# A change to a kernel

A Trainium2 kernel in raw Bass. Each change is traced through the code before it is run; then its result is given, and at the end why.

## The inputs

The reference program's inputs, by name, type and shape:

~~~text
L0_attn_x: float32 [16, 256, 128]
L0_attn_phazor_init_re: float32 [128]
L0_attn_phazor_init_im: float32 [128]
L0_attn_phazor_angle: float32 [128]
L0_attn_ln_minus_ln_phazor_abs: float32 [128]
L0_attn_last_conv_re: float32 [128]
L0_attn_last_conv_im: float32 [128]
L0_attn_ln_phazor_scale: float32 [128]
L0_ffn_router: float32 [128, 8]
L0_ffn_experts_gate: float32 [8, 128, 64]
L0_ffn_experts_up: float32 [8, 128, 64]
L0_ffn_experts_down: float32 [8, 64, 128]
L0_ffn_shared_gate: float32 [128, 128]
L0_ffn_shared_up: float32 [128, 128]
L0_ffn_shared_down: float32 [128, 128]
L1_attn_gamma: float32 [128]
L1_attn_w_q: float32 [128, 1024]
L1_attn_w_kv: float32 [128, 2048]
L1_attn_null_kv: float32 [16, 4, 64]
L1_attn_q_scale: float32 [64]
L1_attn_k_scale: float32 [64]
L1_attn_w_out: float32 [1024, 128]
L1_ffn_router_w: float32 [128, 4]
L1_ffn_router_b: float32 [4]
L1_ffn_load_balancer: float32 [4]
L1_ffn_sw_w1: float32 [128, 512]
L1_ffn_sw_w3: float32 [128, 512]
L1_ffn_sw_w2: float32 [512, 128]
L1_ffn_me_eq_w: float32 [128, 128]
L1_ffn_me_eq_b: float32 [128]
L1_ffn_me_wv: float32 [128, 128]
L1_ffn_me_bv: float32 [128]
L1_ffn_me_wo: float32 [128, 128]
L1_ffn_me_bo: float32 [128]
L1_ffn_me_c1w: float32 [128, 256]
L1_ffn_me_c1b: float32 [256]
L1_ffn_me_c2w: float32 [256, 128]
L1_ffn_me_c2b: float32 [128]
L1_ffn_ce_syn_w: float32 [128, 128]
L1_ffn_ce_syn_b: float32 [128]
L1_ffn_ce_wv: float32 [128, 128]
L1_ffn_ce_bv: float32 [128]
L1_ffn_ce_wo: float32 [128, 128]
L1_ffn_ce_bo: float32 [128]
L1_ffn_ce_n1g: float32 [128]
L1_ffn_ce_n1b: float32 [128]
L1_ffn_ce_f1w: float32 [128, 256]
L1_ffn_ce_f1b: float32 [256]
L1_ffn_ce_f2w: float32 [256, 128]
L1_ffn_ce_f2b: float32 [128]
L1_ffn_ce_n2g: float32 [128]
L1_ffn_ce_n2b: float32 [128]
L1_ffn_ce_gen_w: float32 [128, 128]
L1_ffn_ce_gen_b: float32 [128]
L1_ffn_ml_w1: float32 [128, 512]
L1_ffn_ml_b1: float32 [512]
L1_ffn_ml_w2: float32 [512, 128]
L1_ffn_ml_b2: float32 [128]
~~~

## The kernel

This version passes the check below. Parts that the changes do not touch are left out, as marked.

~~~python
from contextlib import ExitStack
import numpy as np
from concourse import mybir
F32 = mybir.dt.float32
F32R = mybir.dt.float32r
I32 = mybir.dt.int32
U32 = mybir.dt.uint32
ALU = mybir.AluOpType
ACT = mybir.ActivationFunctionType
AX_X = mybir.AxisListType.X
P = 128
EPS = 1e-5
# ... lines 13 to 119 left out
a_scores.0 f_out.3 a_scores.1 a_mix.0 a_mix.1 a_mix.2 a_scores.2 a_mix.3 a_oT.0 a_scores.3 a_mix.4 a_oT.1 a_mix.5
# ... lines 121 to 124 left out
f_stats.0 f_stats.1 a_ss.0.0 f_apply.0 f_apply.1 a_ss.0.1 a_ss.1.0 a_u.0.0 f_route f_ce a_u.0.1 f_hid.0 f_ce_apply a_ss.1.1 f_hid.1 a_u.1.0
a_u.1.1 a_ss.2.0 f_pick a_ss.2.1 f_hid.2 a_null a_u.2.0 f_ce2 a_ss.3.0 a_u.2.1 a_ss.3.1 f_hid.3 a_u.3.0 a_u.3.1
f_ce2_apply f_out.0 a_nexp f_out.1 f_out.2 a_mix.0 f_out.3 a_mix.1 a_mix.2 a_mix.3 a_mix.4 a_mix.5 a_mix.6 a_mix.7
a_mix.8 a_mix.9 a_mix.10 a_mix.11 a_mix.12 a_mix.13 f_end_stats a_mix.14 a_mix.15 f_end a_o.0 a_o.1 a_end.0 a_end.1
""",
    "ACT": """
a_m.0 a_m.1 f_turn.0 f_turn.1 f_sw.0 f_pick f_me.0 a_t.0 f_sw.1 a_m.2 f_ceT a_v.0 f_sw.2 f_relu.0 f_relu.1 a_t.1 a_m.3 f_sw.3
a_v.1 a_t.2 f_ml.0 f_ml.1 f_ml.2 a_t.3 f_me.1 a_v.2 f_ml.3 f_ce2T a_v.3 a_scores.0 a_nexp a_scores.1 a_scores.2
# ... lines 133 to 136 left out
f_stats.0 f_stats.1 a_ss.0.0 a_ss.0.1 a_ss.1.0 f_ce a_ss.1.1 f_ce_apply a_ss.2.0 a_ss.2.1 a_ss.3.0 a_ss.3.1 f_ce2 f_bias
a_scores.0 a_scores.1 a_scores.2 a_scores.3 a_scores.4 a_scores.5 a_scores.6 a_scores.7 a_keep f_end_stats a_o.0 a_o.1
""",
# ... lines 140 to 157 stand in the diff
    def __init__(self, sem, per):
        self.sem, self.per = sem, per
    def at(self, g, n=None):
        return g * self.per + (self.per if n is None else n)
class Norm:
    def __init__(self, sb, signal, name, more=0, twice=False):
# ... lines 164 to 167 left out
        self.steps = signal(name + "_steps", 13 + more)
        self.rooted = signal(name + "_rooted", 1)
        self.scale, self.add = (1.0 + EPS, EPS * EPS) if twice else (1.0, EPS)
class HalfNorm:
    def __init__(self, sb, signal, name, more=0, twice=False):
        self.six = sb(name + "_six", [P, 4, 6])
        self.mv = sb(name + "_mv", [P, 4, 2])
        self.var = sb(name + "_var", [P, 4])
        self.rstd = sb(name + "_rstd", [P, 4])
        self.steps = [signal(f"{name}_steps{h}", 7 + more) for h in range(2)]
        self.rooted = [signal(f"{name}_rooted{h}", 1) for h in range(2)]
        self.scale, self.add = (1.0 + EPS, EPS * EPS) if twice else (1.0, EPS)
def program(nc, a, out):
    x = a["L0_attn_x"]
    B, L, D = x.shape
    SEQ = 2
    G = B // SEQ
    T = SEQ * L // P
    N = T * P
    H, DH, NULLS = 16, 64, 2
# ... lines 188 to 191 left out
    J1 = I1 // P
    E1 = a["L1_ffn_router_w"].shape[1]
# ... lines 194 to 196 left out
    MID = P // 2 - 1
    STEEP = 2
    LOW = 32
    with ExitStack() as ctx:
        def sb(name, shape, dt=F32):
            return ctx.enter_context(nc.sbuf_tensor(name, shape, dt))
        def sem(name):
            return ctx.enter_context(nc.semaphore(name))
        def signal(name, per):
            return Signal(sem(name), per)
        bank = [ctx.enter_context(nc.psum_tensor(f"bank{i}", [P, 512], F32)) for i in range(8)]
# ... lines 208 to 244 left out
        w_sw1 = sb("w_sw1", [P, I1])
        w_sw3 = sb("w_sw3", [P, I1])
        w_sw2 = sb("w_sw2", [P, J1, P])
        w_me = sb("w_me", [P, 2 * P])
# ... lines 249 to 251 left out
        w_gen = sb("w_gen", [P, P])
        w_ml1 = sb("w_ml1", [P, I1])
        w_ml2 = sb("w_ml2", [P, J1, P])
        b_me = sb("b_me", [P, 2])
        b_f1 = sb("b_f1", [P, 2])
        b_ml = sb("b_ml", [P, J1])
# ... lines 258 to 263 left out
        x1 = sb("x1", [P, T, D])
        x2n = sb("x2n", [P, T, D])
        x2 = sb("x2", [P, T, D])
        x3 = sb("x3", [P, T, D])
        x4 = sb("x4", [P, T, D])
        x4m = sb("x4m", [P, T, D])
        xlT = split_weight("xlT", N)
        xaT = split_weight("xaT", N)
        xmT = sb("xmT", [P, N])
        conv = sb("conv", [P, 4, N])
        tanh1 = sb("tanh1", [P, N])
        tanh0 = sb("tanh0", [P, N])[:]
        ce_rows = sb("ce_rows", [P, T, D])
        ce_T = x4m[:].rearrange("p t d -> p (t d)")
# ... lines 278 to 308 left out
        pick1 = sb("pick1", [P, 2, T, 8])
# ... lines 310 to 317 left out
        hid_sw = [mixed_flat[:, j, :] for j in range(4)]
        hid_me = [mixed_flat[:, 4 + j, :] for j in range(2)]
# ... lines 320 to 326 stand in the diff
                 "nz", "theta", "r", "gate", "gamma", "qs", "ks", "eq_b", "me_bv", "me_bo", "syn_b",
                 "ce_bv", "n1b", "n2b", "n1g", "n2g"]
        col = {n: vec[:, i:i + 1] for i, n in enumerate(vlist)}
# ... lines 330 to 375 left out
        pool_made = sem("pool_made")
# ... lines 377 to 382 left out
        w0_rest = sem("w0_rest")
        w0_made = sem("w0_made")
        alibi_made = sem("alibi_made")
# ... lines 386 to 390 left out
        nk_rooted = sem("nk_rooted")
        raw_made = sem("raw_made")
# ... lines 393 to 398 stand in the diff
        stored = signal("stored", 16)
        n_x = Norm(sb, signal, "n_x")
        n_y = Norm(sb, signal, "n_y", more=1)
        n_l = Norm(sb, signal, "n_l")
        n_d = HalfNorm(sb, signal, "n_d", more=1)
        n_a = HalfNorm(sb, signal, "n_a", twice=True)
        n_o = HalfNorm(sb, signal, "n_o", more=1)
        n_m = HalfNorm(sb, signal, "n_m")
# ... lines 407 to 412 stand in the diff
                for k in range(2 if s[0] == "a_v" else 4)]
        USES = len(ring)
# ... lines 415 to 456 left out
        f_cols = signal("f_cols", 2)
        f_pick = signal("f_pick", 10 + 2 * T)
        f_coefd = signal("f_coefd", 1)
        f_gap = signal("f_gap", 1)
        f_gu = signal("f_gu", J1)
        f_tanh = signal("f_tanh", J1)
        f_hid = signal("f_hid", 2 * J1)
        f_me = signal("f_me", 2)
        f_meg = signal("f_meg", 2)
        f_ml = signal("f_ml", J1)
        f_mlg = signal("f_mlg", J1)
        f_ce = signal("f_ce", 4)
        f_ced = signal("f_ced", 3)
        f_res = signal("f_res", 2)
        f_cec = signal("f_cec", 2)
        f_r = signal("f_r", 2)
# ... lines 473 to 484 stand in the diff
            return slice(2 * h * P, 2 * h * P + 2 * P)
        def rows3(ap):
# ... lines 487 to 489 left out
        POOL_SLOPE = POOL_SEL + 6 + H
        POOL_FILLED = POOL_SLOPE + 8
        ACT_MADE = 17
        block = ctx.enter_context(nc.Block())
        def play(steps, S, **group):
            for name, *rest in S:
                if name.lower() in steps:
                    steps[name.lower()](*([] if name[0] == "s" else [group[name[0]]]), *rest)
        def plan(name, steps):
            play(steps, table(PROLOGUE[name]), e=0, l=0, E=1)
            play(steps, table(FIRST[name]), e=2, l=1, a=0)
            for i in range(1, G - 2):
                play(steps, table(MIDDLE[name]), e=i + 2, l=i + 1, a=i, f=i - 1)
            play(steps, table(LAST_L[name]), l=G - 1, a=G - 2, f=G - 3)
# ... lines 504 to 509 left out
        def first(g):
            return known(g) and g == 0
        xv = x.rearrange("(g s) (b p) d -> g p (s b) d", s=SEQ, p=P)
        ov = out.rearrange("(g s) (b p) d -> g p (s b) d", s=SEQ, p=P)
# ... lines 514 to 553 left out
        def _(sp):
            def load_x(g):
                sp.wait_ge(n_y.steps.sem, n_y.steps.at(g - 1))
                sp.dma_start(xin[:], xv[g]).then_inc(x_loaded.sem, 16)
            def store(g):
                sp.wait_ge(n_f.steps.sem, n_f.steps.at(g))
                sp.dma_start(ov[g], x4[:]).then_inc(stored.sem, 16)
            sp.sem_inc(stored.sem, stored.per)
            sp.sem_inc(x_loaded.sem, x_loaded.per)
            for name, v in (("lnabs", "L0_attn_ln_minus_ln_phazor_abs"), ("scale", "L0_attn_ln_phazor_scale"),
# ... lines 564 to 566 left out
                sp.dma_start(col[name], column(a[v])).then_inc(loaded0, 16)
            for dst, src in loads2:
                sp.dma_start(dst, src, allow_slow_non_contiguous=True).then_inc(loaded2, 16)
            for dst, src in loads3:
                sp.dma_start(dst, src, allow_slow_non_contiguous=True).then_inc(loaded3, 16)
            load_x(1)
            load_x(2)
            for i in range(1, G - 2):
                load_x(i + 2)
# ... lines 576 to 583 stand in the diff
            def made_by(i):
                n[0] += 1
                i.then_inc(pool_made, 1)
# ... lines 587 to 589 left out
            pool.wait_ge(pool_made, n[0])
# ... lines 591 to 593 left out
            def s_sel():
                made_by(pool.memset(sel_f, 0.0))
                for r in range(2):
                    pool.wait_ge(pool_made, n[0])
                    made_by(pool.memset(sel_f[LOW * r:LOW * r + E0, :], 1.0))
                for r in range(2):
                    sel_r = sel_f[LOW * r:LOW * r + E0, :]
                    pool.wait_ge(pool_made, n[0])
                    made_by(pool.affine_select(out=sel_r, in_=sel_r, compare_op=ALU.is_ge, fill=0.0, base=0,
                                               pattern=[[1, HID0]], channel_multiplier=-(HID0 // E0)))
                for r in range(2):
                    sel_r = sel_f[LOW * r:LOW * r + E0, :]
                    pool.wait_ge(pool_made, n[0])
                    made_by(pool.affine_select(out=sel_r, in_=sel_r, compare_op=ALU.is_ge, fill=0.0, base=HID0 // E0 - 1,
                                               pattern=[[-1, HID0]], channel_multiplier=HID0 // E0))
                pool.wait_ge(pool_made, n[0])
# ... lines 610 to 638 left out
            def root(norm):
                def step(g):
                    pool.wait_ge(norm.steps.sem, norm.steps.at(g, 9))
                    pool.tensor_tensor(norm.rstd[:], norm.var[:], minus_half[:, 0:4], ALU.pow).then_inc(norm.rooted.sem, 1)
                return step
            def half_root(norm):
                def step(g, h):
                    pool.wait_ge(norm.steps[h].sem, norm.steps[h].at(g, 5))
                    pool.tensor_tensor(norm.rstd[:, 2 * h:2 * h + 2], norm.var[:, 2 * h:2 * h + 2], minus_half[:, 0:2],
                                       ALU.pow).then_inc(norm.rooted[h].sem, 1)
                return step
# ... lines 650 to 657 left out
            def keep_x2(g):
                for h in range(2):
                    if not first(g):
                        pool.wait_ge(n_o.steps[h].sem, n_o.steps[h].at(g - 1))
                    pool.wait_ge(n_d.steps[h].sem, n_d.steps[h].at(g))
# ... lines 663 to 675 left out
            def ce_residual2(g):
                pool.wait_ge(stored.sem, stored.at(g))
                pool.wait_ge(n_c.steps.sem, n_c.steps.at(g))
                pool.tensor_tensor(ce_res, ce_rows[:], row_g1[:].unsqueeze(1).to_broadcast([P, T, D]), ALU.mult).then_inc(f_res.sem, 1)
                pool.wait_ge(f_res.sem, f_res.at(g, 1))
# ... lines 681 to 690 stand in the diff
                    pool.tensor_tensor(terms[e - 1], row_out[:, e, :].unsqueeze(1).to_broadcast([P, T, D]),
                                       pick1[:, 0, :, e:e + 1].to_broadcast([P, T, D]), ALU.mult).then_inc(f_bias.sem, 1)
                    if e > 1:
                        pool.wait_ge(f_bias.sem, f_bias.at(g, 2 * e - 2))
                        pool.tensor_tensor(mix_bias, mix_bias, terms[e - 1], ALU.add).then_inc(f_bias.sem, 1)
            plan("POOL", {
                "s_sel": s_sel, "s_slopes": s_slopes, "s_fill": s_fill, "s_colb": s_colb, "s_scale": null_norms,
# ... lines 698 to 704 stand in the diff
            n = [0]
            def made_by(i):
                n[0] += 1
# ... lines 708 to 719 left out
            def s_phase():
# ... lines 721 to 724 left out
                act.wait_ge(pool_made, POOL_TIME)
# ... lines 726 to 732 left out
            def s_w0():
# ... lines 734 to 736 left out
                act.activation(w0_down[:], w0_down[:], ACT.Copy, scale=0.5).then_inc(w0_rest, 1)
                act.wait_ge(pool_made, POOL_SEL)
                act.activation(sel[:], sel_f, ACT.Copy).then_inc(w0_rest, 1)
                act.activation(coef0[:], sel_f, ACT.Copy, scale=0.0).then_inc(w0_rest, 1)
            def s_alibi():
                act.wait_ge(pool_made, POOL_SLOPE)
                for dst, hs, i in ((bias_k0[:, 0:STEEP], slice(0, STEEP), 0), (bias_k0b[:], slice(0, STEEP), 1),
                                   (bias_k1[:, 0:STEEP], slice(0, STEEP), 0), (bias_k0[:, STEEP:H], slice(STEEP, H), 2),
                                   (bias_k1[:, STEEP:H], slice(STEEP, H), 3)):
                    act.activation(dst, slope[:, hs], ACT.Copy, scale=zraw[:, i:i + 1]).then_inc(alibi_made, 1)
                for k in range(NULLS):
                    for b in range(2):
                        act.activation(bias_null[:, b::2, 0:STEEP, k], slope[:, 0:STEEP].unsqueeze(1).to_broadcast([P, T // 2, STEEP]), ACT.Copy,
                                       scale=float(k - NULLS - MID - P * b)).then_inc(alibi_made, 1)
                    act.activation(bias_null[:, :, STEEP:H, k], slope[:, STEEP:H].unsqueeze(1).to_broadcast([P, T, H - STEEP]), ACT.Copy,
                                   scale=float(k - NULLS - (P - 1))).then_inc(alibi_made, 1)
            def s_scale():
                act.wait_ge(loaded2, 16 * LOADS2)
                act.activation(w_q_raw, w_q_raw, ACT.Copy, scale=col["gamma"]).then_inc(wq_scaled, 1)
                act.activation(w_kv.hi, w_kv_raw, ACT.Copy, scale=col["gamma"]).then_inc(qkv_rounded, 1)
                act.wait_ge(wq_scaled, 1)
                act.activation(w_q.hi, w_q_raw, ACT.Copy).then_inc(qkv_rounded, 1)
            def s_bias():
                act.wait_ge(loaded3, 16 * LOADS3)
                act.activation(w_sw2[:], w_sw2[:], ACT.Copy, scale=0.5).then_inc(f_scaled, 1)
                act.wait_ge(pe_made, 9)
                act.activation(w_f1[:], w_f1[:], ACT.Copy, scale=col["n1g"]).then_inc(f_scaled, 1)
                act.activation(w_gen[:], w_gen[:], ACT.Copy, scale=col["n2g"]).then_inc(f_scaled, 1)
                act.wait_ge(pool_made, POOL_FILLED)
                act.wait_ge(alibi_made, 11)
                act.wait_ge(w0_rest, 3)
            def s_turn():
                act.wait_ge(pe_made, 1)
                made_by(act.activation(nk_zT, bank[0][:, 0:32], ACT.Copy))
                made_by(act.activation(nv_zT, bank[0][:, 32:64], ACT.Copy))
                for i in range(2):
                    made_by(act.activation(wT[4 + i], bank[0][:, 128 * (i + 1):128 * (i + 2)], ACT.Copy))
# ... lines 774 to 785 left out
            def s_fold3():
                act.wait_ge(pe_made, 8)
                made_by(act.activation(w_me[:], bank[2][:, 0:256], ACT.Copy))
# ... lines 789 to 792 left out
            def exps0(g):
                act.wait_ge(l_pick.sem, l_pick.at(g, 2 + 2 * T))
                act.activation(exp0[:], exp0[:], ACT.Exp).then_inc(l_exp.sem, 1)
            def coef_cols(g):
                act.wait_ge(l_routed.sem, l_routed.at(g, 2))
                act.activation(coef0T.hi, bank[6][0:E0, :], ACT.Copy).then_inc(l_cols.sem, 1)
            def tanh_l(g, j):
                act.wait_ge(l_g.sem, l_g.at(g, j + 1))
                if j:
                    act.wait_ge(l_hg.sem, l_hg.at(g, j))
                act.activation(tanh0, bank[4][:], ACT.Tanh, scale=0.5).then_inc(l_tanh.sem, 1)
# ... lines 804 to 806 left out
            def projected(g, t):
                ahead = 4 if t == 1 else 2
                for k in range(4):
                    if k % ahead == 0:
                        for i in range(k, k + ahead):
                            n = use("m", t, i)
                            act.wait_ge(a_put.sem, a_put.at(g, n + 1))
                            act.activation(unit[:, t % 2, i, :], bank[n % 3][:], ACT.Copy).then_inc(a_took.sem, 1)
                    act.wait_ge(a_took.sem, a_took.at(g, use("m", t, k) + 1))
                    if t:
                        act.wait_ge(a_ss.sem, a_ss.at(g, 4 * (t - 1) + 2 * (k // 2) + 1))
                    elif not first(g):
                        act.wait_ge(a_ss.sem, a_ss.at(g - 1, 4 * (T - 1) + 2 * (k // 2) + 1))
                    act.activation(square[:, k, :], unit[:, t % 2, k, :], ACT.Square).then_inc(a_sq.sem, 1)
            def flat(g, t):
                for k in range(4):
# ... lines 823 to 828 left out
                    else:
                        act.activation(dst, src, ACT.Copy, scale=qk_scale[:]).then_inc(a_took.sem, 1)
# ... lines 831 to 839 left out
            def score_exps(g, c):
                for s in range(2):
# ... lines 842 to 845 left out
                    if h < STEEP:
                        act.activation(probs[h % 4][:, :, 0, :], k0[:, :, 0, :], ACT.Exp, bias=bias_k0[:, h:h + 1], scale=8.0)
                        act.activation(probs[h % 4][:, :, 1, :], k0[:, :, 1, :], ACT.Exp, bias=bias_k0b[:, h:h + 1],
                                       scale=8.0).then_inc(a_exp.sem, 1)
                    else:
                        act.activation(probs[h % 4][:, :, 0:2, :], k0, ACT.Exp, bias=bias_k0[:, h:h + 1],
                                       scale=8.0).then_inc(a_exp.sem, 1)
                    act.wait_ge(a_s.sem, a_s.at(g, 2 * c + 2))
                    act.activation(probs[h % 4][:, :, 2, :], k1, ACT.Exp, bias=bias_k1[:, h:h + 1],
                                   scale=8.0).then_inc(a_exp.sem, 1)
# ... lines 856 to 861 left out
            def f_apply(g, h):
                act.wait_ge(f_turned.sem, f_turned.at(g, h + 1))
                act.activation(xmT[:, half(h)], bank[4 + h][:, half(h)], ACT.Copy).then_inc(f_cols.sem, 1)
            def f_route(g):
                act.wait_ge(f_pick.sem, f_pick.at(g, 3 + 2 * T))
# ... lines 867 to 881 stand in the diff
            def f_relu_(g, j):
                act.wait_ge(f_r.sem, f_r.at(g, j + 1))
                act.activation(hid_relu[j], bank[6 + j][:], ACT.Relu, bias=b_f1[:, j:j + 1]).then_inc(f_relu.sem, 1)
            def f_ce2_apply(g):
                act.wait_ge(f_gT.sem, f_gT.at(g))
                act.activation(ce_T, bank[6][:], ACT.Copy).then_inc(f_cec.sem, 1)
            plan("ACT", {
# ... lines 889 to 893 left out
                "f_turn": f_apply, "f_pick": f_route, "f_sw": f_sw, "f_me": f_me_, "f_ml": f_ml_,
                "f_cet": f_ce_apply, "f_relu": f_relu_, "f_ce2t": f_ce2_apply,
            })
        @block.vector
        def _(dve):
# ... lines 899 to 907 left out
            def s_phase():
# ... lines 909 to 913 left out
                dve.wait_ge(pool_made, POOL_TIME)
# ... lines 915 to 928 left out
                link(V.tensor_scalar(col["gate"], col["r"], -1.0, 1.0, ALU.mult, ALU.add))
# ... lines 930 to 934 left out
                link(V.tensor_scalar(conv_a[:], part_a[:, 0:L], col["gate"], None, ALU.mult))
                link(V.tensor_scalar(part_b[:, 0:L], c0, col["init_im"], None, ALU.mult))
                link(V.scalar_tensor_tensor(out=part_b[:, 0:L], in0=s0, scalar=col["init_re"], in1=part_b[:, 0:L], op0=ALU.mult, op1=ALU.add))
                link(V.tensor_scalar(conv_b[:], part_b[:, 0:L], col["gate"], None, ALU.mult))
# ... lines 939 to 944 left out
                link(V.tensor_scalar(conv_c[:], part_a[:, 0:L], col["gate"], None, ALU.mult))
# ... lines 946 to 1023 left out
            def half_stats(norm, g, h, tile):
                s = norm.steps[h]
                for t in tiles(h):
                    V.bn_stats(norm.six[:, t, :], tile(t)).then_inc(s.sem, 1)
                dve.wait_ge(s.sem, s.at(g, 2))
                dve.sem_inc(dve_passed, 1)
                for t in tiles(h):
                    V.bn_aggr(norm.mv[:, t, :], norm.six[:, t, :]).then_inc(s.sem, 1)
                dve.wait_ge(s.sem, s.at(g, 4))
                V.tensor_scalar(norm.var[:, 2 * h:2 * h + 2], norm.mv[:, 2 * h:2 * h + 2, 1], norm.scale, norm.add,
                                ALU.mult, ALU.add).then_inc(s.sem, 1)
            def half_apply(norm, g, h, dst, tile):
                dve.wait_ge(norm.rooted[h].sem, norm.rooted[h].at(g))
                for t in tiles(h):
                    V.tensor_scalar(dst[:, t, :], tile(t), norm.mv[:, t, 0:1], norm.rstd[:, t:t + 1],
                                    ALU.subtract, ALU.mult).then_inc(norm.steps[h].sem, 1)
            def half_residual(norm, g, h, dst, normed, res):
                dve.wait_ge(norm.steps[h].sem, norm.steps[h].at(g, 7))
                ts = slice(2 * h, 2 * h + 2)
                V.tensor_tensor(dst[:, ts, :], normed[:, ts, :], res[:, ts, :], ALU.add).then_inc(norm.steps[h].sem, 1)
# ... lines 1044 to 1198 left out
            def f_stats(g, h):
                dve.wait_ge(n_o.steps[h].sem, n_o.steps[h].at(g))
                half_stats(n_m, g, h, lambda t: x3[:, t, :])
            def f_apply(g, h):
# ... lines 1203 to 1209 left out
            def f_ce_apply(g):
                apply(n_c, g, ce_rows, lambda t: ce_rows[:, t, :])
            def f_ce2(g):
                dve.wait_ge(f_ce.sem, f_ce.at(g))
                dve.wait_ge(f_res.sem, f_res.at(g))
                V.tensor_tensor(ce_rows[:], rows3(bank[6][:]), ce_res, ALU.add).then_inc(f_ced.sem, 1)
                dve.wait_ge(f_ced.sem, f_ced.at(g, 3))
                stats(n_c2, g, lambda t: ce_rows[:, t, :])
            def f_ce2_apply(g):
                apply(n_c2, g, ce_rows, lambda t: ce_rows[:, t, :])
            def f_route(g):
                s = f_pick
                for b in range(2):
                    dve.wait_ge(f_ce.sem, f_ce.at(g, b + 1))
# ... lines 1224 to 1234 left out
            def f_pick_(g):
                s = f_pick
# ... lines 1237 to 1243 left out
                for j in range(2):
                    V.tensor_tensor(pick1[:, j, :, :], expert_no[:], idf1[:, :, j:j + 1].to_broadcast([P, T, 8]), ALU.is_equal).then_inc(s.sem, 1)
                dve.wait_ge(s.sem, s.at(g, k + 5))
                for j in range(2):
                    V.tensor_tensor(pick1[:, j, :, :], pick1[:, j, :, :], wt1[:, :, j:j + 1].to_broadcast([P, T, 8]), ALU.mult).then_inc(s.sem, 1)
                dve.wait_ge(s.sem, s.at(g, k + 7))
                V.tensor_tensor(pick1[:, 0, :, :], pick1[:, 0, :, :], pick1[:, 1, :, :], ALU.add).then_inc(f_coefd.sem, 1)
# ... lines 1251 to 1268 stand in the diff
            def f_end(g):
                apply(n_f, g, x4m, lambda t: x4m[:, t, :])
                dve.wait_ge(stored.sem, stored.at(g))
                add_residual(n_f, g, x4, x4m, x3)
            plan("DVE", {
# ... lines 1274 to 1276 left out
                "l_norm": l_norm, "l_turn3": l_turn3, "l_ct": l_cT, "l_xl": l_xl, "l_route": l_route, "l_pick": l_pick_, "l_coef": l_coef, "l_hg": l_hg_, "l_hu": l_hu_,
                "l_hc": l_hc_, "l_dstats": l_down_, "l_end": l_end, "l_astats": a_stats, "l_aapply": a_apply,
                "a_null": a_null, "a_ss": a_sums, "a_u": a_units,
# ... lines 1280 to 1286 stand in the diff
            mm = nc.tensor.matmul
            def mm3(dst, left, right):
                mm(dst, left.hi, right.hi, start=True, stop=False)
                mm(dst, left.hi, right.lo, start=False, stop=False)
                return mm(dst, left.lo, right.hi, start=False, stop=True)
            def turn(dst, src):
                for t in range(4):
                    last = nc.tensor.transpose(dst[:, t * P:(t + 1) * P], src(t), ident[:])
                return last
            pe.wait_ge(pool_made, POOL_IDENT)
            def s_w0():
                pe.wait_ge(w0_made, 1)
                pe.wait_ge(w0_rest, 3)
            def s_turn():
# ... lines 1301 to 1304 left out
                for i in range(2):
                    last = nc.tensor.transpose(bank[0][:, (i + 1) * P:(i + 2) * P], ce_raw[i], ident[:])
                last.then_inc(pe_made, 1)
# ... lines 1308 to 1311 left out
                for i in range(3):
                    last = nc.tensor.transpose(bank[7][:, i * P:(i + 1) * P], me_raw[i], ident[:])
                last.then_inc(pe_made, 1)
            def s_fold1():
                pe.wait_ge(act_made, 14)
                mm(bank[7][:, 3 * P:], wT[5], ce_raw[2], start=True, stop=True).then_inc(pe_made, 1)
                mm(bank[1][:, 0:2 * P], wT[2], me_c1, start=True, stop=True).then_inc(pe_made, 1)
            def s_fold2():
                pe.wait_ge(act_made, 15)
                mm(bank[1][:, 2 * P:], wT[1], me_p1, start=True, stop=True).then_inc(pe_made, 1)
# ... lines 1322 to 1324 left out
            def s_fold4():
# ... lines 1326 to 1332 left out
                for j in range(2):
                    js = slice(j * P, (j + 1) * P)
# ... lines 1335 to 1341 left out
                for c in range(8):
                    last = mm(bank[7][0:H * NULLS, P:2 * P], nv_pad[:, c, :], w_out[:, c, :], start=(c == 0), stop=(c == 7))
# ... lines 1344 to 1359 left out
            def l_route(g):
                pe.wait_ge(l_low.sem, l_low.at(g, 1))
                for t in range(T):
                    last = mm3(bank[3][:, 8 * t:8 * t + 8], xlT[:, t * P:(t + 1) * P], w0_router)
# ... lines 1364 to 1366 left out
            def l_cT(g):
# ... lines 1368 to 1370 left out
                for t in range(T):
                    last = nc.tensor.transpose(bank[6][0:E0, t * P:(t + 1) * P], pick0[:, 0, t, :], ident[:])
# ... lines 1373 to 1391 left out
            def l_down_(g, t):
# ... lines 1393 to 1395 left out
                for j in range(J0 + 1):
                    last = mm(bank[4 + t // 2][:, t * P:(t + 1) * P], hid0[:, j, t * P:(t + 1) * P], w0_down[:, j, :],
# ... lines 1398 to 1406 left out
            def a_null(g):
# ... lines 1408 to 1412 left out
                for t in range(T):
                    last = mm3(bank[3][:, 32 * t:32 * t + 32], xaT[:, t * P:(t + 1) * P], w_nk)
# ... lines 1415 to 1438 left out
            def a_scores(g, c):
# ... lines 1440 to 1447 left out
                def key1(s, b):
                    rs = slice(64 * s, 64 * s + 64)
                    ts = slice(2 * P * b + P, 2 * P * (b + 1))
# ... lines 1451 to 1464 left out
            def a_mix_(g, h):
# ... lines 1466 to 1477 left out
                for t in range(T):
                    b, k = t // 2, t % 2
                    dst = bank[pv_bank(g, h)][:, t * P:(t + 1) * P]
                    last = mm(dst, pr[:, b, 2 * k, :], wide_val(t, h), start=True, stop=(k == 0))
                    if k:
                        last = mm(dst, pr[:, b, 1, :], wide_val(t - 1, h), start=False, stop=True)
                last.then_inc(a_pv.sem, 1)
            def a_oT_(g, c):
# ... lines 1486 to 1491 left out
                elif c == 0:
                    pe.wait_ge(f_eb.sem, f_eb.at(g - 1))
# ... lines 1494 to 1497 left out
                else:
                    pe.wait_ge(a_pn.sem, a_pn.at(g))
                    for t in range(T):
                        last = nc.tensor.transpose(bank[1][0:H * NULLS, t * P:(t + 1) * P],
                                                   null_p[:, t, :, :].rearrange("p h n -> p (h n)"), ident[:])
                    last.then_inc(a_oT.sem, 1)
            def a_out_(g, h):
                pe.wait_ge(a_oc.sem, a_oc.at(g))
                for t in tiles(h):
                    ts = slice(t * P, (t + 1) * P)
                    for c in range(8):
                        mm(out_bank(h)[:, ts], outT[:, c, ts], w_out[:, c, :], start=(c == 0), stop=False)
                    last = mm(out_bank(h)[:, ts], null_pT[:, ts], w_nv[:], start=False, stop=True)
                last.then_inc(a_out.sem, 1)
            def f_turn(g, h):
                pe.wait_ge(n_m.steps[h].sem, n_m.steps[h].at(g))
                if not (known(g) and g == G - 1):
                    pe.wait_ge(l_low.sem, l_low.at(g + 1, 3 + h))
                half_turn(h, x4m).then_inc(f_turned.sem, 1)
            def f_ce_(g, h):
                pe.wait_ge(f_cols.sem, f_cols.at(g, h + 1))
                for t in tiles(h):
                    last = mm(ce_and_logits(h)[:, t % 2, :], xmT[:, t * P:(t + 1) * P], w_cr[:], start=True, stop=True)
# ... lines 1521 to 1555 stand in the diff
                pe.wait_ge(f_relu.sem, f_relu.at(g))
                for t in range(T):
                    ts = slice(t * P, (t + 1) * P)
                    for j in range(2):
                        last = mm(bank[6][:, ts], hid_relu[j][:, ts], w_f2[:, j, :], start=(j == 0), stop=(j == 1))
                last.then_inc(f_ce.sem, 1)
            def f_ce2_apply(g):
                pe.wait_ge(n_c2.steps.sem, n_c2.steps.at(g))
                turn(bank[6], lambda t: ce_rows[:, t, :]).then_inc(f_gT.sem, 1)
            def f_out(g, t):
                ts = slice(t * P, (t + 1) * P)
# ... lines 1567 to 1582 stand in the diff
                "e_turn1": e_turn1, "l_turn2": l_turn2, "l_turn3": l_turn3, "l_route": l_route, "l_ct": l_cT,
                "l_g": l_g_, "l_u": l_u_, "l_c": l_c_, "l_down": l_down_,
# ... lines 1585 to 1591 stand in the diff
    for name, value in inputs.items():
        v = np.ascontiguousarray(value)
        arrays[f"in_{name}"] = v
# ... lines 1595 to 1605 left out
~~~

## The check

Each version is built for the chip and then run in the instruction-level simulator with its race detector on. The run must end, and the outputs must be finite and agree with the reference within bounds. A version can fail by a data race, a semaphore race, a deadlock, NaN or inf, wrong values, a read of memory that it has not written, or a refusal by the build. The simulator fills memory that was never written with NaN and refuses most reads of bytes that still belong to an earlier tile.

## Change 1, to the kernel above

~~~diff
--- before.py
+++ after.py
@@ -140,18 +140,16 @@
 }
 LAST_F = {
     "PE": """
-f_turn.0 f_turn.1 f_ce.0 f_ce.1 f_sw.0 f_me.0 f_sw.1 f_ceT f_relu.0 f_relu.1 f_sw.2 f_ce2 f_sw.3 f_me.1 f_ml.0 f_ml.1 f_ce2T f_ml.2
-f_ml.3 f_out.0 f_out.1 f_out.2 f_out.3
+f_turn.0 f_turn.1 f_ce.0 f_ce.1 f_sw.0 f_me.0 f_sw.1 f_ceT f_relu.0 f_relu.1 f_sw.2 f_ce2 f_sw.3 f_me.1 f_ml.0 f_ml.1 f_ce2T f_ml.2 f_ml.3 f_out.0 f_out.1 f_out.2 f_out.3 f_gen.0 f_gen.1
 """,
     "DVE": """
-f_stats.0 f_stats.1 f_apply.0 f_apply.1 f_route f_ce f_hid.0 f_ce_apply f_pick f_hid.1 f_hid.2 f_ce2 f_hid.3 f_ce2_apply f_out.0 f_out.1
-f_out.2 f_out.3 f_end_stats f_end
+f_stats.0 f_stats.1 f_apply.0 f_apply.1 f_route f_ce f_hid.0 f_ce_apply f_pick f_hid.1 f_hid.2 f_ce2 f_hid.3 f_ce2_apply f_out.0 f_out.1 f_out.2 f_out.3 f_gen.0 f_zstats.0 f_gen.1 f_zstats.1 f_zend.0 f_zend.1
 """,
     "ACT": """
 f_turn.0 f_turn.1 f_sw.0 f_me.0 f_pick f_sw.1 f_ceT f_relu.0 f_relu.1 f_sw.2 f_sw.3 f_me.1 f_ml.0 f_ml.1 f_ce2T f_ml.2 f_ml.3
 """,
     "POOL": """
-f_stats.0 f_stats.1 f_ce f_ce_apply f_ce2 f_bias f_end_stats
+f_stats.0 f_stats.1 f_ce f_ce_apply f_ce2 f_bias f_zstats.0 f_zstats.1
 """,
 }
 class Signal:
@@ -320,7 +318,6 @@
         hid_relu = [mixed_flat[:, 6 + j, :] for j in range(2)]
         hid_ml = [square[:, j, :] for j in range(4)]
         null_pT = tanh1[0:H * NULLS, :]
-        mix_bias = ce_rows[:]
         ce_res = x4[:]
         outT = qT
         vlist = ["angle", "lnabs", "scale", "init_re", "init_im", "last_re", "last_im", "decay", "z",
@@ -393,6 +390,7 @@
         pad_made = sem("pad_made")
         v2_made = sem("v2_made")
         all_set = sem("all_set")
+        last_stored = sem("last_stored")
         dve_passed = sem("dve_passed")
         pool_passed = sem("pool_passed")
         x_loaded = signal("x_loaded", 16)
@@ -407,6 +405,7 @@
         n_c = Norm(sb, signal, "n_c")
         n_c2 = Norm(sb, signal, "n_c2")
         n_f = Norm(sb, signal, "n_f", more=1)
+        n_z = HalfNorm(sb, signal, "n_z", more=1)
         def table(text):
             return [(n, *map(int, rest)) for n, *rest in (step.split(".") for step in text.split())]
         ring = [(s[0][2], *s[1:], k) for s in table(MIDDLE["PE"]) if s[0] in ("a_m", "a_t", "a_v")
@@ -473,12 +472,33 @@
         f_relu = signal("f_relu", 2)
         f_gT = signal("f_gT", 1)
         f_e = signal("f_e", T)
+        f_gen = signal("f_gen", 2)
         f_bias = signal("f_bias", 5)
         f_eb = signal("f_eb", E1 * T)
         def ce_and_logits(b):
             return bank[6 + b][:, 0:2 * (P + 8)].rearrange("p (t d) -> p t d", t=2)
         def out_bank(h):
             return bank[7 if h else 3]
+        def ending(g):
+            return g == G - 1
+        def sw_banks(g, j):
+            return (bank[0], bank[1]) if ending(g) and j % 2 else (bank[4], bank[5])
+        def me_bank(g, j):
+            return bank[2 + j] if ending(g) else bank[7]
+        def ml_bank(g, j):
+            return bank[2 + j % 2] if ending(g) else bank[4 + j % 2]
+        def mix_bank(g, t):
+            return bank[(4, 5, 0, 1)[t]] if ending(g) else bank[4 + t]
+        def gen_bank(h):
+            return bank[2 + h]
+        def tanh_f(g, j):
+            return conv[:, 0, :] if ending(g) and j % 2 else tanh1[:]
+        def mixed_out(g):
+            return x1 if ending(g) else x4m
+        def mix_terms(g):
+            if ending(g):
+                return [conv[:, k, :].rearrange("p (t d) -> p t d", t=T) for k in (1, 2, 3)]
+            return (ce_rows[:], ce_res, ce_res)
         def tiles(h):
             return range(2 * h, 2 * h + 2)
         def half(h):
@@ -576,8 +596,11 @@
                 store(i - 1)
             store(G - 3)
             store(G - 2)
-            store(G - 1)
-            sp.wait_ge(stored.sem, stored.at(G))
+            for h in range(2):
+                sp.wait_ge(n_z.steps[h].sem, n_z.steps[h].at(0))
+                sp.dma_start(ov[G - 1][:, 2 * h:2 * h + 2, :], x4[:, 2 * h:2 * h + 2, :]).then_inc(last_stored, 16)
+            sp.wait_ge(stored.sem, stored.at(G - 1))
+            sp.wait_ge(last_stored, 32)
         @block.gpsimd
         def _(pool):
             n = [0]
@@ -681,10 +704,12 @@
                 pool.tensor_tensor(ce_res, ce_res, row_res[:].unsqueeze(1).to_broadcast([P, T, D]), ALU.add).then_inc(f_res.sem, 1)
             def weigh_biases(g):
                 pool.wait_ge(f_coefd.sem, f_coefd.at(g))
-                pool.wait_ge(f_gT.sem, f_gT.at(g))
+                if not ending(g):
+                    pool.wait_ge(f_gT.sem, f_gT.at(g))
                 if not (known(g) and g >= G - 2):
                     pool.wait_ge(n_l.steps.sem, n_l.steps.at(g + 2))
-                terms = (ce_rows[:], ce_res, ce_res)
+                terms = mix_terms(g)
+                mix_bias = terms[0]
                 for e in range(1, E1):
                     if e == E1 - 1:
                         pool.wait_ge(f_bias.sem, f_bias.at(g, e))
@@ -698,7 +723,7 @@
                 "e_stats": root(n_x), "e_scan": conv_gains, "l_turn2": root(n_y), "l_res": root(n_l), "l_dstats": half_root(n_d),
                 "l_astats": half_root(n_a), "a_keep": keep_x2, "a_ss": norms, "a_scores": mask, "a_o": half_root(n_o),
                 "f_stats": half_root(n_m), "f_ce": root(n_c), "f_ce_apply": ce_residual2, "f_ce2": root(n_c2),
-                "f_bias": weigh_biases, "f_end_stats": root(n_f),
+                "f_bias": weigh_biases, "f_end_stats": root(n_f), "f_zstats": lambda g, h: half_root(n_z)(0, h),
             })
         @block.scalar
         def _(act):
@@ -867,15 +892,15 @@
                 act.activation(gap1[:], gap1[:], ACT.Tanh, scale=0.5).then_inc(f_gap.sem, 1)
             def f_sw(g, j):
                 act.wait_ge(f_gu.sem, f_gu.at(g, j + 1))
-                act.activation(tanh1[:], bank[4][:], ACT.Tanh, scale=0.5).then_inc(f_tanh.sem, 1)
+                act.activation(tanh_f(g, j), sw_banks(g, j)[0][:], ACT.Tanh, scale=0.5).then_inc(f_tanh.sem, 1)
             def f_me_(g, j):
                 act.wait_ge(f_me.sem, f_me.at(g, j + 1))
-                act.activation(hid_me[j], bank[7][:], ACT.Gelu, bias=b_me[:, j:j + 1]).then_inc(f_meg.sem, 1)
+                act.activation(hid_me[j], me_bank(g, j)[:], ACT.Gelu, bias=b_me[:, j:j + 1]).then_inc(f_meg.sem, 1)
             def f_ml_(g, j):
                 act.wait_ge(f_ml.sem, f_ml.at(g, j + 1))
                 if j == 0 and not (known(g) and g == G - 1):
                     act.wait_ge(a_ss.sem, a_ss.at(g + 1))
-                act.activation(hid_ml[j], bank[4 + j % 2][:], ACT.Gelu, bias=b_ml[:, j:j + 1]).then_inc(f_mlg.sem, 1)
+                act.activation(hid_ml[j], ml_bank(g, j)[:], ACT.Gelu, bias=b_ml[:, j:j + 1]).then_inc(f_mlg.sem, 1)
             def f_ce_apply(g):
                 act.wait_ge(f_ce.sem, f_ce.at(g, 3))
                 act.activation(ce_T, bank[6][:], ACT.Copy).then_inc(f_cec.sem, 1)
@@ -1251,18 +1276,33 @@
             def f_sw(g, j):
                 s = f_hid
                 dve.wait_ge(f_tanh.sem, f_tanh.at(g, j + 1))
-                V.scalar_tensor_tensor(out=hid_sw[j], in0=tanh1[:], scalar=1.0, in1=bank[4][:], op0=ALU.add, op1=ALU.mult).then_inc(s.sem, 1)
+                gate, up = sw_banks(g, j)
+                V.scalar_tensor_tensor(out=hid_sw[j], in0=tanh_f(g, j), scalar=1.0, in1=gate[:], op0=ALU.add, op1=ALU.mult).then_inc(s.sem, 1)
                 dve.wait_ge(s.sem, s.at(g, 2 * j + 1))
-                V.tensor_tensor(hid_sw[j], hid_sw[j], bank[5][:], ALU.mult).then_inc(s.sem, 1)
+                V.tensor_tensor(hid_sw[j], hid_sw[j], up[:], ALU.mult).then_inc(s.sem, 1)
             def f_out(g, t):
                 dve.wait_ge(f_e.sem, f_e.at(g, t + 1))
                 if t == 0:
                     dve.wait_ge(f_bias.sem, f_bias.at(g))
-                for e in range(E1):
-                    if e:
-                        dve.wait_ge(f_eb.sem, f_eb.at(g, E1 * t + e))
-                    V.scalar_tensor_tensor(out=x4m[:, t, :], in0=bank[4 + t][:, e * P:(e + 1) * P], scalar=pick1[:, 0, t, e:e + 1],
-                                           in1=x4m[:, t, :] if e else mix_bias[:, t, :], op0=ALU.mult, op1=ALU.add).then_inc(f_eb.sem, 1)
+                acc = mixed_out(g)[:, t, :]
+                for n, e in enumerate((0, 1, 3) if ending(g) else range(E1)):
+                    if n:
+                        dve.wait_ge(f_eb.sem, f_eb.at(g, (3 if ending(g) else E1) * t + n))
+                    V.scalar_tensor_tensor(out=acc, in0=mix_bank(g, t)[:, e * P:(e + 1) * P], scalar=pick1[:, 0, t, e:e + 1],
+                                           in1=acc if n else mix_terms(g)[0][:, t, :], op0=ALU.mult, op1=ALU.add).then_inc(f_eb.sem, 1)
+            def f_gen_(g, h):
+                dve.wait_ge(f_gen.sem, f_gen.at(g, h + 1))
+                dve.wait_ge(f_eb.sem, f_eb.at(g, 3 * T))
+                for t in tiles(h):
+                    V.scalar_tensor_tensor(out=x1[:, t, :], in0=gen_bank(h)[:, t * P:(t + 1) * P], scalar=pick1[:, 0, t, 2:3],
+                                           in1=x1[:, t, :], op0=ALU.mult, op1=ALU.add).then_inc(f_eb.sem, 1)
+            def z_stats(g, h):
+                dve.wait_ge(f_eb.sem, f_eb.at(g, 3 * T + 2 * h + 2))
+                half_stats(n_z, 0, h, lambda t: x1[:, t, :])
+            def z_end(g, h):
+                half_apply(n_z, 0, h, x1, lambda t: x1[:, t, :])
+                dve.wait_ge(stored.sem, stored.at(g))
+                half_residual(n_z, 0, h, x4, x1, x3)
             def f_end_stats(g):
                 dve.wait_ge(f_eb.sem, f_eb.at(g))
                 stats(n_f, g, lambda t: x4m[:, t, :])
@@ -1280,7 +1320,7 @@
                 "a_nexp": a_nexp_, "a_mix": a_mixes, "a_o": a_out_, "a_end": a_end,
                 "f_stats": f_stats, "f_apply": f_apply, "f_route": f_route, "f_pick": f_pick_, "f_ce": f_ce_,
                 "f_ce_apply": f_ce_apply, "f_ce2": f_ce2, "f_ce2_apply": f_ce2_apply, "f_hid": f_sw, "f_out": f_out,
-                "f_end_stats": f_end_stats, "f_end": f_end,
+                "f_end_stats": f_end_stats, "f_end": f_end, "f_gen": f_gen_, "f_zstats": z_stats, "f_zend": z_end,
             })
         @block.tensor
         def _(pe):
@@ -1521,35 +1561,47 @@
                 last.then_inc(f_ce.sem, 1)
             def f_sw(g, j):
                 js = slice(j * P, (j + 1) * P)
-                if j:
+                gate, up = sw_banks(g, j)
+                if j == 0:
+                    pe.wait_ge(f_cols.sem, f_cols.at(g))
+                elif not ending(g):
                     pe.wait_ge(f_hid.sem, f_hid.at(g, 2 * j))
-                else:
-                    pe.wait_ge(f_cols.sem, f_cols.at(g))
-                mm(bank[4][:], w_sw1[:, js], xmT[:], start=True, stop=True)
-                mm(bank[5][:], w_sw3[:, js], xmT[:], start=True, stop=True).then_inc(f_gu.sem, 1)
+                elif j >= 2:
+                    pe.wait_ge(f_hid.sem, f_hid.at(g, 2 * j - 2))
+                mm(gate[:], w_sw1[:, js], xmT[:], start=True, stop=True)
+                mm(up[:], w_sw3[:, js], xmT[:], start=True, stop=True).then_inc(f_gu.sem, 1)
             def f_me_(g, j):
                 js = slice(j * P, (j + 1) * P)
-                if j:
+                if ending(g):
+                    pe.wait_ge(f_cols.sem, f_cols.at(g))
+                elif j:
                     pe.wait_ge(f_meg.sem, f_meg.at(g, 1))
                     pe.wait_ge(f_relu.sem, f_relu.at(g, 2))
                 else:
                     pe.wait_ge(f_pick.sem, f_pick.at(g, 2))
                     pe.wait_ge(f_ced.sem, f_ced.at(g, 2))
-                mm(bank[7][:], w_me[:, js], xmT[:], start=True, stop=True).then_inc(f_me.sem, 1)
+                mm(me_bank(g, j)[:], w_me[:, js], xmT[:], start=True, stop=True).then_inc(f_me.sem, 1)
             def f_ml_(g, j):
                 js = slice(j * P, (j + 1) * P)
-                if j < 2:
+                if ending(g) and j < 2:
+                    pe.wait_ge(f_meg.sem, f_meg.at(g, j + 1))
+                elif j < 2:
                     pe.wait_ge(f_hid.sem, f_hid.at(g))
                 else:
                     pe.wait_ge(f_mlg.sem, f_mlg.at(g, j - 1))
-                mm(bank[4 + j % 2][:], w_ml1[:, js], xmT[:], start=True, stop=True).then_inc(f_ml.sem, 1)
+                mm(ml_bank(g, j)[:], w_ml1[:, js], xmT[:], start=True, stop=True).then_inc(f_ml.sem, 1)
             def f_ce_apply(g):
                 pe.wait_ge(n_c.steps.sem, n_c.steps.at(g))
+                if ending(g):
+                    pe.wait_ge(f_pick.sem, f_pick.at(g, 2))
                 turn(bank[6], lambda t: ce_rows[:, t, :]).then_inc(f_ce.sem, 1)
             def f_relu_(g, j):
                 js = slice(j * P, (j + 1) * P)
                 pe.wait_ge(f_cec.sem, f_cec.at(g, 1))
-                if j:
+                if ending(g) and j:
+                    pe.wait_ge(f_pick.sem, f_pick.at(g, 2))
+                    pe.wait_ge(f_ced.sem, f_ced.at(g, 2))
+                elif j:
                     pe.wait_ge(f_meg.sem, f_meg.at(g, 1))
                 mm(bank[6 + j][:], w_f1[:, js], ce_T, start=True, stop=True).then_inc(f_r.sem, 1)
             def f_ce2(g):
@@ -1567,16 +1619,26 @@
                 if t == 0:
                     pe.wait_ge(f_mlg.sem, f_mlg.at(g))
                     pe.wait_ge(f_meg.sem, f_meg.at(g))
-                    pe.wait_ge(f_cec.sem, f_cec.at(g))
-                out_b = bank[4 + t]
+                    if ending(g):
+                        pe.wait_ge(f_hid.sem, f_hid.at(g))
+                    else:
+                        pe.wait_ge(f_cec.sem, f_cec.at(g))
+                out_b = mix_bank(g, t)
                 for j in range(J1):
                     mm(out_b[:, 0:P], hid_sw[j][:, ts], w_sw2[:, j, :], start=(j == 0), stop=(j == J1 - 1))
                 for j in range(2):
                     mm(out_b[:, P:2 * P], hid_me[j][:, ts], w_c2[:, j, :], start=(j == 0), stop=(j == 1))
-                mm(out_b[:, 2 * P:3 * P], ce_T[:, ts], w_gen[:], start=True, stop=True)
+                if not ending(g):
+                    mm(out_b[:, 2 * P:3 * P], ce_T[:, ts], w_gen[:], start=True, stop=True)
                 for j in range(J1):
-                    last = mm(out_b[:, 3 * P:], hid_ml[j][:, ts], w_ml2[:, j, :], start=(j == 0), stop=(j == J1 - 1))
-                last.then_inc(f_e.sem, 1)
+                    done = mm(out_b[:, 3 * P:], hid_ml[j][:, ts], w_ml2[:, j, :], start=(j == 0), stop=(j == J1 - 1))
+                done.then_inc(f_e.sem, 1)
+            def f_gen_(g, h):
+                pe.wait_ge(f_cec.sem, f_cec.at(g))
+                pe.wait_ge(f_mlg.sem, f_mlg.at(g))
+                for t in tiles(h):
+                    done = mm(gen_bank(h)[:, t * P:(t + 1) * P], ce_T[:, t * P:(t + 1) * P], w_gen[:], start=True, stop=True)
+                done.then_inc(f_gen.sem, 1)
             plan("PE", {
                 "s_w0": s_w0, "s_turn": s_turn, "s_fold1": s_fold1, "s_fold2": s_fold2, "s_fold3": s_fold3, "s_fold4": s_fold4,
                 "s_split": s_split,
@@ -1585,7 +1647,7 @@
                 "l_x": l_x, "a_null": a_null, "a_m": a_m, "a_t": a_t, "a_v": a_v,
                 "a_scores": a_scores, "a_mix": a_mix_, "a_ot": a_oT_, "a_out": a_out_,
                 "f_turn": f_turn, "f_ce": f_ce_, "f_sw": f_sw, "f_me": f_me_, "f_ml": f_ml_,
-                "f_cet": f_ce_apply, "f_relu": f_relu_, "f_ce2": f_ce2, "f_ce2t": f_ce2_apply, "f_out": f_out,
+                "f_cet": f_ce_apply, "f_relu": f_relu_, "f_ce2": f_ce2, "f_ce2t": f_ce2_apply, "f_out": f_out, "f_gen": f_gen_,
             })
 def build(nc, inputs):
     arrays, args = {}, {}
~~~

### Trace

1. Hunks in order.
 - The `LAST_F` tables gain `f_gen`, `f_zstats` and `f_zend`, and lose `f_end_stats f_end`.
 - The `mix_bias` alias goes. `last_stored`, `n_z` and `f_gen` arrive.
 - Helpers choose banks and buffers when `g == G - 1`: sw uses 4,5 and 0,1; me uses 2,3; ml uses 2,3; mix uses 4,5,0,1; gen uses 2,3. The odd tanh goes to `conv[:,0]`, terms to `conv[:,1..3]`, the mixed output to `x1`.
 - SP stores the last group in two halves.
 - POOL `f_bias` drops the `f_gT` wait for the last group.
 - ACT and DVE follow the helpers. DVE's `f_out` skips expert 2, and `f_gen_` adds it.
 - PE waits change in `f_sw`, `f_me_`, `f_ml_`, `f_ce_apply`, `f_relu_` and `f_out`. `f_gen_` is new.

2. Plan and names. `play` looks up `name.lower()` and passes `group["f"]`, so `f_gen.0` calls `f_gen_(G-1, 0)` on PE and DVE. `f_zstats` is keyed on DVE and POOL, `f_zend` on DVE. In `plan`, `g` comes from a Python range, and the earlier printed calls give f at most G-3. The LAST_A driver line is left out. `ending` is a plain comparison.

3. sw banks. PE j=0 waits `f_cols.at(g)` and writes banks 4,5. j=1 has no wait and writes 0,1. Could banks 0,1 still have a reader from attention? `f_cols` needs `f_turned`, which needs `n_m.steps`; DVE `f_stats` waits `n_o.steps[h].at(g)`, which follows the out projection, and that waited `a_oc.at(g)`. The attention copies of bank 1, and the score and mix reads before them, lie on that data path. j=2 waits `f_hid` at 2 (j=0's two increments, so 4,5 are read out); j=3 waits 4 (0,1 read out).

4. tanh buffers. ACT j=2 rewrites `tanh1` after `f_gu` 3, issued only after `f_hid` 2, when DVE has read `tanh1`. j=3 rewrites `conv[:,0]` after `f_hid` 4 in the same way. `conv` served the e and l stages of group G-1, whose results feed x3 before any `f_cols`. Aliases in the omitted declarations cannot be checked.

5. me and ml banks. Bank 3 is `out_bank(0)`. Is its DVE read over before `f_me`? Its result feeds `n_o`, on the same chain, and `f_me_` waits `f_cols.at(g)`, both halves. `f_ml.0` waits `f_meg` 1 (bank 2 read), `f_ml.1` waits 2 (bank 3 read), `f_ml.2` waits `f_mlg` 1 and `f_ml.3` waits `f_mlg` 2. Each bank has its previous Gelu finished.

6. Waits lost on banks 6,7. The old `f_me.0` waited `f_pick` 2 and `f_ced` 2, shielding `f_ceT` and `f_relu.1`. Now `f_ce_apply` waits `n_c.steps.at(g)`, which implies the `f_ced` copies feeding the norm, and `f_pick` 2 explicitly. `f_relu.1` on bank 7 waits both by name. Bank 7 has no Gelu reader in this group, so dropping `f_meg` there is sound.

7. `f_out` on PE. It waits `f_mlg`, `f_meg` and `f_hid` at their full counts; `f_hid` 8 frees 4,5,0,1 and completes `hid_sw`. The accumulation groups in one bank run one after another. The Trainium skill's PSUM page says a first matmul clears written bits over the whole bank, not data; finished groups keep their values. Columns 2P:3P are left unwritten. Does DVE read them? Its loop is over e in (0, 1, 3), so never.

8. Count `f_eb`, per 16. `f_out` gives 3 × 4 = 12, waiting `3*t+n` in place: t=0 waits 1,2; t=3 waits 10,11. `f_gen.0` waits 12 and lifts it to 14; `f_zstats.0` waits 12+0+2 = 14; `f_gen.1` lifts it to 16, and `f_zstats.1` waits 16. All increments and waits are DVE's.

9. `f_gen`. PE waits `f_cec` 2, so the second `ce_T` is written, and `f_mlg` 4, so banks 2,3 are read out. `ce_T` lies in `x4m`; would mixed output overwrite it before this late read? `mixed_out` is `x1` here, and z writes `x1` and `x4`. DVE reads the matching `gen_bank(h)` columns after `f_gen` h+1; while it reads bank 2, PE writes bank 3.

10. Biases. POOL no longer waits `f_gT`. The old terms were in `ce_rows` and `ce_res`, still live; the new ones are `conv[:,1..3]`, distinct from the tanh at index 0. Increments: e=1 gives 1; e=2 gives 2, waits 2, adds to 3; e=3 waits 3, gives 4, waits 4, adds to 5. DVE waits `f_bias.at(g)` = 5 at t=0, which covers `pick1` through `f_coefd` as well. `N` = T·P reshapes to t by d like `ce_T` does.

11. Ending norm. `half_stats` gives 2+2+1 = 5; POOL waits `at(0,5)`; apply gives 7; residual waits 7 and gives 8 = 7 + `more`. SP waits 8 per half. x1 is rewritten by `half_apply` only after `rooted`, past both `bn_stats` reads. `x4` is also `ce_res`; its last DVE read fed `f_ced` 3, waited for by DVE. `stored.at(G-1)` covers the initial 16 and G-1 stores, so x4's prior DMA is over. Constants equal those of `n_f`.

12. SP tail. Both DMAs add 16 to `last_stored` and only 32 is waited, the full total, so the partial count hazard on the Trainium skill's DMA page does not arise. `stored.at(G-1)` matches the stores still issued. Nothing waits for the missing `n_f` of the last group.

13. Deadlock. PE `f_sw.2` needs DVE `f_hid.0`, which needs ACT `f_sw.0`, early in each queue. PE `f_sw.3` needs `f_hid.1`, before DVE's `f_ce2`. `f_ce2` on DVE needs PE `f_ce2` after `f_relu` 2, ahead of `f_sw.3` on PE. ACT's `f_pick` waits DVE `f_route`, early. POOL reaches `f_ce2` before `f_bias`, and DVE's `f_out` follows both. `f_ce2T` needs `f_ce2_apply`, after `f_hid.3`, whose `f_sw.3` precedes it. No cycle shows.

14. Legality and space. `f_gen_` takes one PSUM tensor input; POOL touches SBUF only. `n_z` adds 160 bytes per partition and six semaphores arrive; totals cannot be formed from the printed lines.

15. Weighing: no fault found. The riskiest access is PE's sw.1 write to banks 0,1 without its own wait, closed by the earlier `pe.wait_ge(f_cols.sem, f_cols.at(g))`; the reuse of `conv` and `x1` rests partly on unseen aliases. The forecast is a pass.

Verdict before the run: it passes the check (chance of passing: 84 in 100).

### Result

The version deadlocked.

~~~text
DeadlockException: Deadlock detected!
simulate(): machine quiescent with 7 timeline(s) still parked — deadlock:
  Core 0: DVE is stuck at I-8034 (EventSemaphore, just before kernel.py:1297): f_gen (Sem222) is 2 and must be >= 15. Everything found on this core that adds to it has run; PE I-13947 (Matmult, kernel.py:1640) is the last in program order.
  Core 0: ACT is stuck at I-13954 (EventSemaphore, just after kernel.py:903): barrier_Pool_Activation_PE_DVE_SP_release (Sem97) is 0 and must be >= 1. PL I-13963 (EventSemaphore) would add 4, but comes 5 instructions after I-1145, where PL is stuck.
  Core 0: PE is stuck at I-13956 (EventSemaphore, just after kernel.py:1640): barrier_Pool_Activation_PE_DVE_SP_release (Sem97) is 0 and must be >= 1. PL I-13963 (EventSemaphore) would add 4, but comes 5 instructions after I-1145, where PL is stuck.
  Core 0: PL is stuck at I-1145 (TensorTensor, kernel.py:670): n_z_steps0 (Sem159) is 0 and must be >= 5. DVE I-8038 (BNStats, kernel.py:1052) would add 1, but comes 3 instructions after I-8034, where DVE is stuck; 7 more instructions would add to it.
  Core 0: SP is stuck at I-140 (DMACopy, kernel.py:601): n_z_steps0 (Sem159) is 0 and must be >= 8. DVE I-8038 (BNStats, kernel.py:1052) would add 1, but comes 3 instructions after I-8034, where DVE is stuck; 7 more instructions would add to it.
~~~

## Trying a fix

The message has DVE waiting just before line 1297 for f_gen to reach 15, while it is 2 and every increment has run. `f_gen_` on PE stands only in `LAST_F`: `f_gen.0` and `f_gen.1` add one each, total 2. `signal("f_gen", 2)` and `f_gen.at(g, h + 1)` give 2g + h + 1; with g = G - 1, 15 means G = 8 and seven earlier groups that never add. POOL and SP then starve on n_z_steps0 (5 and 8), and PE and ACT at the closing barrier. The change's added DVE wait is the fault. It must count from group 0, as `n_z` already does. Adding increments in earlier groups would only pad the count. `f_eb` does receive 16 in every group, and `last_stored` is counted plainly; neither has the slip.

~~~diff
--- before.py
+++ after.py
@@ -1292,5 +1292,5 @@
                                            in1=acc if n else mix_terms(g)[0][:, t, :], op0=ALU.mult, op1=ALU.add).then_inc(f_eb.sem, 1)
             def f_gen_(g, h):
-                dve.wait_ge(f_gen.sem, f_gen.at(g, h + 1))
+                dve.wait_ge(f_gen.sem, f_gen.at(0, h + 1))
                 dve.wait_ge(f_eb.sem, f_eb.at(g, 3 * T))
                 for t in tiles(h):
~~~

The waits become 1 and 2, exactly what PE's two groups of matmuls supply, and the second increment follows the first on PE. DVE then reaches `f_zstats`, whose counts 5, 7 and 8 close for POOL and SP. No space or count is added. The remaining risk is the tail, which has not run yet: `x1`, the `x4` residual and the split stores, with aliases and final values unseen. A pass is likely. Chance of passing: 88 in 100.

The patched version passed the check.

The run confirms the cause, and the patch cures the fault: the check passed, with its race detector on, though not on a chip. The waits of 1 and 2 keep each read behind its matmuls; no order is added and no part of the change is given up. The forecast's "counts 5, 7 and 8 close for POOL and SP" is off: 7 is DVE's own wait, and the increments to 7 and 8 come from `f_zend`, not from `f_zstats`. The tail's use of `x1` was not wholly untried either: DVE's `f_out` had already written it.

## Why change 1 failed

A wait must not ask for more than the increments that run. `at` multiplies `g` by `per`, which assumes that the signal advances fully in every earlier group; a signal confined to `LAST_F` does not. Before the change expert 2 was part of `f_out`, whose signal `f_e` advances in each group. A chip would hang too, since no instruction can raise the semaphore further; the Trainium skill's page on debugging hangs lists unsatisfiable semaphore waits as a cause.

The trace in hindsight. Step 9 went wrong. "DVE reads the matching `gen_bank(h)` columns after `f_gen` h+1" drops the `g` of `f_gen.at(g, h + 1)` and treats the wait as local to the group, without listing the increments of the earlier groups.

Step 13 repeated the omission: it looked for cycles among the engines and closed with "No cycle shows", but never asked whether each target could be reached. Its closing words are true, since the stall is no cycle, but they do not rule out a deadlock. The "no fault found" of step 15 is false.

Step 11 checked the sibling correctly, since `n_z` is used as `at(0,5)` and `half_stats(n_z, 0, h, ...)`. That zero was the clue: another signal that advances only in the last group was written with `g`. The patched version gives both the same base.

Step 8's count of `f_eb` stands, because that signal still advances 16 per group. Its closing sentence, that all increments and waits are DVE's, is false: PE's `a_oT_` has `pe.wait_ge(f_eb.sem, f_eb.at(g - 1))`, which the count of 16 still satisfies.

To carry over. When a change adds a signal whose steps do not run in every group, count all its increments over the whole run and compare them with each wait's absolute target, g times the per-group count included. Looking for cycles does not find a target that nothing can reach.
